# A change to a kernel

A Trainium2 kernel in raw Bass. Each change is traced through the code before it is run; then its result is given, and at the end why.

## The inputs

From the reference program:

~~~python
kernel_name = 'mk_gnn_resnorm_d1_gnn_r8_1375a5'
_drawn_inputs = setup_inputs
def setup_inputs(seed: int=0):
    np.random.seed(seed)
    _w = jnp.asarray
    def _rec_inputs():
        import jax
        import jax.numpy as jnp
        _gk = jax.random.key(seed)
        x = -0.000202 + 1 * jax.random.normal(jax.random.fold_in(_gk, 1), (6250, 128), jnp.float32)
        _s = jax.random.randint(jax.random.fold_in(_gk, 2), (50000,), 0, 6250, jnp.int32)
        _d = jax.random.randint(jax.random.fold_in(_gk, 3), (50000,), 0, 6250, jnp.int32)
        _loop = jnp.arange(6250, dtype=jnp.int32)
        src = jnp.concatenate([_s, _d, _loop])
        dst = jnp.concatenate([_d, _s, _loop])
        _o = jnp.argsort(dst, stable=True)
        src = src[_o]
        dst = dst[_o]
        edge_type_40 = jax.random.randint(jax.random.fold_in(_gk, 13), (106250,), 0, 40, jnp.int32)
        return (x, src, dst, edge_type_40)
    x, src, dst, edge_type_40 = _rec_inputs()
    def _L0_gnn_setup():
        import jax, jax.numpy as jnp
        import numpy as np
        N, E, D, R = (6250, 200000, 128, 40)
        DIFFUSION_STEPS = 1
        key = jax.random.key(seed)
        ks = jax.random.split(key, 8)
        return {'h': jax.random.normal(ks[0], (N, D), dtype=jnp.float32), 'rFeatures': jax.random.normal(ks[1], (R, D), dtype=jnp.float32), 'relation_weights': jax.random.normal(ks[2], (R, D, D), dtype=jnp.float32) * (1.0 / np.sqrt(D)), 'loop_weight': jax.random.normal(ks[3], (D, D), dtype=jnp.float32) * (1.0 / np.sqrt(D)), 'norm': jax.random.uniform(ks[4], (N, 1), dtype=jnp.float32), 'edge_src': jax.random.randint(ks[5], (E,), 0, N, dtype=jnp.int32), 'edge_dst': jax.random.randint(ks[6], (E,), 0, N, dtype=jnp.int32), 'edge_type': jax.random.randint(ks[7], (E,), 0, R, dtype=jnp.int32)}
    _L0_gnn_all = _L0_gnn_setup()
    _L0_gnn_in = {k: v for k, v in _L0_gnn_all.items() if k in ('rFeatures', 'relation_weights', 'loop_weight')}
    del _L0_gnn_all
    return {'x': x, 'src': src, 'dst': dst, 'edge_type_40': edge_type_40, 'L0_gnn_rFeatures': _L0_gnn_in['rFeatures'], 'L0_gnn_relation_weights': _L0_gnn_in['relation_weights'], 'L0_gnn_loop_weight': _L0_gnn_in['loop_weight']}
def setup_inputs(seed=0):
    import zlib
    import numpy as np
    out = dict(_drawn_inputs(seed))
    spreads = {}
    factors = {}
    for name, (base, spread) in spreads.items():
        noise = np.random.default_rng([zlib.crc32(name.encode()), seed]).standard_normal(out[name].shape)
        drawn = base * np.exp(spread * noise) if base else spread * noise
        out[name] = jnp.asarray(drawn.astype(out[name].dtype))
    for name, factor in factors.items():
        out[name] = (out[name] * factor).astype(out[name].dtype)
    return out
~~~

## The kernel

This version passes the check below. Parts that the changes do not touch are left out, as marked.

~~~python
from contextlib import ExitStack
import concourse.bass as bass
from concourse import mybir
ALU = mybir.AluOpType
AX = mybir.AxisListType
F32 = mybir.dt.float32
BF16 = mybir.dt.bfloat16
FP16 = mybir.dt.float16
I32 = mybir.dt.int32
U8 = mybir.dt.uint8
F32R = mybir.dt.float32r
P = 128
N, E, D, R = 6250, 106250, 128, 40
EPS = 1e-05
BANK = 512
BLOCK = P
BLOCKS = -(-N // BLOCK)
LAST_ROWS = N - (BLOCKS - 1) * BLOCK
TPB = 17
TILES = BLOCKS * TPB
FULL = E // P
REST = E - FULL * P
assert TILES * P >= E
WIN = 12
COLS = R + 1
SEGS = 5
SEG = BLOCK + WIN
AHEAD = 7
BEHIND = 5
LEAD, LEAD_STEP = 17, 4
COLS_T = TILES + TPB
POS = 20
POS_LOAD = 4
ROUND_SHIFT = 10
ROUND_MULT = -(-(1 << ROUND_SHIFT) // SEGS)
assert all(b * ROUND_MULT >> ROUND_SHIFT == b // SEGS for b in range(BLOCKS + 1))
HOTS = 8
HALF = 8
HALVES = [range(0, HALF), range(HALF, TPB)]
BANKS = 6
assert AHEAD >= BANKS and HOTS > AHEAD
PAIR = 2
assert HALF % PAIR == 0
SAFE = 6
CLEAR_HEAD, CLEAR_TAIL = 8, 9
NEXT_SEG = 12
SUMS_FROM = 10
SUMS_SLOTS = 31
LAST_SHARE = 3
FIN_AT, DEG_AT = 8, 16
LN_STEPS = 9
W_LOAD = 5
W_LOADS = R // W_LOAD + 1
CHECKS = 8
CLEARS = range(0, 1), range(1, 2)
USED = -(-E // P)
RAW = 2 * TPB
RAW_SEG = SEGS - 1
GROUPS = -(-TPB // 2)
HIGH_AHEAD = 4
LOW_AHEAD = 3
LAST = BLOCKS - 1
FREE_W = 25
PAIRED = 46
SUMS = PAIRED // 2 + BLOCKS - PAIRED
PLAIN_BLOCKS = 3
PLAIN = PLAIN_BLOCKS * TPB
X_ROWS = N // P
X_LEFT = N - P * X_ROWS
STAGE = 4
STAGES = X_ROWS // STAGE + 1
assert X_ROWS % STAGE == 0
STAGE_BUFS = 8
X_BUFS = 2
STAGED_FIRST = 2
STAGED_BEFORE = 5
HIGH_AT = {0: (4, 6, 15), 1: (0, 2)}
LOW_AT = {0: (1, 2, 4, 6, 8, 16), 1: (1, 4)}
G_NODES = 448
G_CHUNKS = BLOCKS * BLOCK // G_NODES
G_RELS = 4
G_GROUPS = R // G_RELS
G_SETUP = 2
G_STEPS = 3 + R + 3 * G_CHUNKS
assert G_CHUNKS * G_NODES == BLOCKS * BLOCK and G_GROUPS * G_RELS == R
PARTS = 2
# ... lines 87 to 90 left out
def slot_at(i, k):
    return i * TPB + k
def sum_of(c):
    return c // 2 if c < PAIRED else c - PAIRED + PAIRED // 2
def blocks_of(g):
    return (2 * g, 2 * g + 1) if g < PAIRED // 2 else (g + PAIRED // 2,)
def sums_slots(g):
    if g < PAIRED // 2 - 1:
        first = slot_at(2 * g + 2, SUMS_FROM)
        return first, first + SUMS_SLOTS
    return {PAIRED // 2 - 1: (slot_at(LAST - 2, SUMS_FROM), slot_at(LAST - 1, 11)),
            PAIRED // 2: (slot_at(LAST - 1, 11), slot_at(LAST, 8)),
            PAIRED // 2 + 1: (slot_at(LAST, 9), USED)}[g]
def relations_at(slot):
    for g in range(SUMS - 1):
        first, end = sums_slots(g)
        if first <= slot < end:
            if g == SUMS - 2:
                return g, range((slot - first) * LAST_SHARE, (slot - first + 1) * LAST_SHARE)
            n, at = end - first, slot - first
            return g, range(COLS * at // n, COLS * (at + 1) // n)
    return None, range(0)
def fin_slot(c):
    return {44: slot_at(LAST - 1, 16), 45: slot_at(LAST, 5), 46: slot_at(LAST, 11)}.get(c, slot_at(c + 4, 9))
FIN_STEPS = (4, 5, 6, 7, 8, 9, 10, 11, 12, 13, 14, 16)
FIN_EVEN = {k: k - 6 for k in FIN_STEPS}
FIN_TIGHT = {4: 1, 5: 1, 6: 2, 7: 2, 8: 3, 9: 3, 10: 4, 11: 4, 12: 4, 13: 5, 14: 5, 16: 5}
FIN_FROM = {44: 1}
IN_STEPS = 47
def finish_slot(c, k):
    after = FIN_TIGHT[k] + FIN_FROM.get(c, 0) if c >= 44 else FIN_EVEN[k]
    return min(fin_slot(c) + after, BLOCKS * TPB - 1)
def finishes_at(slot):
    return [(c, k) for c in range(IN_STEPS) for k in FIN_STEPS if finish_slot(c, k) == slot]
def fin_at(slot):
    return [c for c in range(IN_STEPS) if fin_slot(c) == slot]
def copies_at(slot):
    return [g for g in range(SUMS - 2) if sums_slots(g)[1] == slot]
def bank_users():
    users = []
    for t in range(USED):
        users.append(("tile", t))
        users += [("fin", c) for c in fin_at(t)]
    return users + [("fin", LAST - 1)]
USERS = bank_users()
BANK_OF = {user: n % BANKS for n, user in enumerate(USERS)}
LAST_USER = {user: USERS[n - BANKS] for n, user in enumerate(USERS) if n >= BANKS}
def bank_of(t):
    return BANK_OF["tile", t]
def build(nc, x, src_main, src_rest, dst_main, dst_rest, type_main, type_rest, r_features, relation_w, loop_w, out):
    with ExitStack() as ctx:
        x_parts = nc.dram_tensor("x_parts", [N, PARTS * D], F32, kind="Internal").ap()
        def sb(name, shape, dt):
            return ctx.enter_context(nc.sbuf_tensor(name, shape, dt))
        def psum(name, shape, dt=F32):
            return ctx.enter_context(nc.psum_tensor(name, shape, dt))
        def sem(name):
            return ctx.enter_context(nc.semaphore(name))
        w = sb("w", [P, COLS, D], F32)
# ... lines 150 to 152 left out
        src = sb("src", [P, COLS_T], I32)
# ... lines 154 to 160 left out
        def pieces(flat):
            at = 0
            while True:
                cols = yield (flat[:, at - cols:at] if at else None)
                at += cols
                assert at <= flat.shape[1]
        def pieces_in(flat):
            made = pieces(flat)
            next(made)
            return made.send
# ... lines 171 to 174 left out
        after = piece(TILES)
# ... lines 176 to 181 left out
        piece = pieces_in(ring[:].rearrange("p r n -> p (r n)"))
        g_agg, g_cnt = piece(BLOCKS * BLOCK), piece(BLOCKS * BLOCK)
        g_rows, g_rows_t, g_msg, g_type, g_cnt_c = (piece(P) for _ in range(5))
        g_hot, g_mask, g_from = piece(G_NODES), piece(R), piece(G_CHUNKS)
        g_src = sb("g_src", [P, 1], I32)
        raw = ring[:, 0:RAW, RAW_SEG * SEG:RAW_SEG * SEG + D]
        rows = sb("rows", [P, TPB, PARTS, D], F32R)
        x_in = sb("x_in", [P, 2, STAGE, D], F32)
        x_out = sb("x_out", [P, 2, STAGE, PARTS, D], F32R)
        hot = sb("hot", [P, HOTS, R * WIN], F32R)
        hot_node = sb("hot_node", [P, TPB, WIN], BF16)
        hot_type = sb("hot_type", [P, TPB, P], BF16)
        agg_sb = sb("agg_sb", [P, 2 * BLOCK + 2], F32)
        deg = sb("deg", [P, 1], F32)
        deg_root = sb("deg_root", [P, 1], F32)
        var_eps = sb("var_eps", [P, 1], F32)
        var_root = sb("var_root", [P, 1], F32)
        norm = sb("norm", [P, 1], F32)
        h_sb = sb("h_sb", [P, D], F32)
# ... lines 201 to 208 left out
        def fin_ps(c):
            return banks[BANK_OF["fin", c]][:, 0:D]
        agg_ps = [psum(f"agg_ps{h}", [P, BANK]) for h in range(2)]
        def half_of(c):
            pair = blocks_of(sum_of(c))
            return sorted(b % SEGS for b in pair).index(c % SEGS)
        def agg_of(c):
            return agg_sb[:, half_of(c) * BLOCK:(half_of(c) + 1) * BLOCK]
        def deg_in(of, c):
            at = len(blocks_of(sum_of(c))) * BLOCK + half_of(c)
            return of[:, at:at + 1]
        ring_segs = ring[:].rearrange("p r (s n) -> p r s n", n=SEG)
        def sums_in(g, r):
            first, last = blocks_of(g)[0] % SEGS, blocks_of(g)[-1] % SEGS
            if first == last:
                return ring_segs[:, r, first:first + 1, 0:BLOCK]
            if first < last:
                return ring_segs[:, r, first:last + 1, 0:BLOCK]
            return ring_segs[:, r, last:first + 1:first - last, 0:BLOCK]
        def sums_out(g):
            n = len(blocks_of(g))
            return agg_ps[g % 2][:, 0:n * BLOCK]
# ... lines 231 to 243 left out
        src_loaded = sem("src_loaded")
# ... lines 245 to 256 left out
        staged = [sem(f"staged{b}") for b in range(STAGE_BUFS)]
# ... lines 258 to 266 left out
        g_idx = sem("g_idx")
        g_gathered = sem("g_gathered")
        g_turned = sem("g_turned")
        g_copied = sem("g_copied")
        g_products = sem("g_products")
        g_step = sem("g_step")
        g_parts = sem("g_parts")
        g_counted = sem("g_counted")
        gather_issued = sem("gather_issued")
        gathered = [sem(f"gathered{k}") for k in range(TPB)]
        types_ready = sem("types_ready")
        hot_ready = sem("hot_ready")
        tile_done = sem("tile_done")
        copied = sem("copied")
        added = sem("added")
        merged = sem("merged")
        cleared = sem("cleared")
        sums_done = sem("sums_done")
        agg_ready = sem("agg_ready")
# ... lines 286 to 291 left out
        def at_least(eng, s, v):
            if not isinstance(v, int) or v > 0:
                eng.wait_ge(s, v)
        def known(i, low):
            return not isinstance(i, int) or i >= low
        def known_less(i, high):
            return not isinstance(i, int) or i < high
        def seg_start(eng, block):
            if isinstance(block, int):
                return block % SEGS * SEG
            return eng.snap((block % SEGS) * SEG, min_val=0, max_val=(SEGS - 1) * SEG)
        def clear_ring(copy, segs):
            for s in segs:
                copy(ring[:, :, s * SEG:s * SEG + WIN], zeros[:])
                ins = copy(ring[:, :, s * SEG + BLOCK:(s + 1) * SEG], zeros[:])
            ins.then_inc(ring_zero, 1)
        def tiles_of(i):
            return min(TPB, USED - i * TPB) if isinstance(i, int) else TPB
        def gathers_into(k, t):
            return len(range(k, t + 1, TPB))
        def rows_in_tile(t):
            return min(P, E - t * P)
        def gathers_through(t):
            return t + 1
        def group_of(t):
            return t // TPB * GROUPS + t % TPB // 2
        def pair_ahead(i, k, by):
            j = k // 2 + by
            return (i, j) if j < GROUPS else (i + 1, j - GROUPS)
        def stage_rows(n):
            if n == STAGES - 1:
                return X_LEFT, 1, x[P * X_ROWS:N, :], x_parts[P * X_ROWS:N, :]
            at = slice(n * STAGE, (n + 1) * STAGE)
            return (P, STAGE, x[0:P * X_ROWS, :].rearrange("(p n) d -> p n d", n=X_ROWS)[:, at],
                    x_parts[0:P * X_ROWS, :].rearrange("(p n) c -> p n c", n=X_ROWS)[:, at])
        def stage_of(first, at, i, k):
            return first + sum(len(at[b]) for b in range(i)) + at[i].index(k)
        def stage_buf(n):
            return (n, 0) if n < STAGE_BUFS else (n % X_BUFS, (n - STAGE_BUFS) // X_BUFS + 1)
        def stage_count(b):
            return len([n for n in range(STAGES) if stage_buf(n)[0] == b])
        def stage_space(n):
            b = stage_buf(n)[0]
            p, rows_each, _, _ = stage_rows(n)
            if b < X_BUFS:
                return x_in[0:p, b, 0:rows_each], x_out[0:p, b, 0:rows_each]
            first, of = (b - X_BUFS) * 6, slice(2 * SEG, 2 * SEG + 2 * D)
            raw_rows = ring[0:p, first + STAGE:first + STAGE + STAGE // 2, of].rearrange("p m (h d) -> p m h d", d=D)
            parts = ring[0:p, first:first + STAGE, of].bitcast(F32R).rearrange("p n (c d) -> p n c d", c=PARTS)
            return raw_rows, parts
        def pair_rows(i, j):
            n = min(2 * j + 2, tiles_of(i)) - 2 * j
            at = slice(2 * j, 2 * j + n)
            if isinstance(i, int):
                start = i % 2 * TPB + 2 * j
                return at, raw[:, start:start + n]
            start = (i % 2) * TPB + 2 * j
            return at, raw[:, bass.ds(start, n)]
        def window(eng, regs, i, k):
            if k % POS_LOAD == 0:
                n = min(POS_LOAD, TPB - k)
                eng.load(regs[k:k + n], pos[i:i + 1, k:k + n])
            return eng.snap(regs[k], min_val=0, max_val=SEGS * SEG - WIN)
        def path(eng, in_order, in_general):
            eng.wait_ge(path_known, 1)
            which = eng.alloc_register(f"path_{eng.engine.name}")
            eng.load(which, general[0:1, 0:1])
            with eng.If_eq(which, 0):
                in_order()
            with eng.Else():
                in_general()
        def g_tiles(tile):
            def loop_on(eng):
                tile(0)
                with eng.Fori(1, TILES) as t:
                    tile(t)
            return loop_on
        def column(t):
            return slice(t, t + 1) if isinstance(t, int) else bass.ds(t, 1)
        def nodes(c):
            return slice(c * BLOCK, (c + 1) * BLOCK) if isinstance(c, int) else bass.ds(c * BLOCK, BLOCK)
        def g_finish(eng, step):
            step(0)
            with eng.Fori(1, BLOCKS - 2) as c:
                step(c)
            for c in range(BLOCKS - 2, BLOCKS):
                step(c)
        block = ctx.enter_context(nc.Block())
        @block.sync
        def _(sp):
            sp.dma_start(src[:, 0:TPB], src_main[:, 0:TPB]).then_inc(first_src_loaded, 16)
            for t, main in ((dst, dst_main), (typ, type_main)):
                sp.dma_start(t[:, 0:FULL], main).then_inc(edges_loaded, 16)
            sp.wait_ge(padded, 1)
            for t, rest in ((dst, dst_rest), (typ, type_rest)):
                sp.dma_start(t[0:REST, FULL:FULL + 1], rest).then_inc(edges_loaded, 16)
            def stage_load(n):
                _, rows_each, of, _ = stage_rows(n)
                b, use = stage_buf(n)
                to = stage_space(n)[0]
                if b >= X_BUFS:
                    to, of = to.rearrange("p m h d -> p m (h d)"), of.rearrange("p (m h) d -> p m (h d)", h=2)
                elif rows_each == 1:
                    to = to.rearrange("p n d -> p (n d)")
                if use:
                    sp.wait_ge(stage_low, n - X_BUFS + 1 if use > 1 else n - STAGE_BUFS + 1)
                sp.dma_start(to, of).then_inc(stage_loaded[b], 16)
            def stage_store(n):
                _, rows_each, _, to = stage_rows(n)
                of = stage_space(n)[1].bitcast(F32)
                sp.wait_ge(stage_low, n + 1)
                sp.dma_start(to, of.rearrange("p n c d -> p n (c d)") if rows_each > 1 else of.rearrange(
                    "p n c d -> p (n c d)")).then_inc(staged[stage_buf(n)[0]], 16)
            for n in range(STAGE_BUFS // 2):
                stage_load(n)
            sp.dma_start(src[:, TPB:FULL], src_main[:, TPB:FULL]).then_inc(src_loaded, 16)
            sp.dma_start(src[0:REST, FULL:FULL + 1], src_rest).then_inc(src_loaded, 16)
            for n in range(STAGE_BUFS // 2, STAGE_BUFS):
                stage_load(n)
            sp.dma_start(loop[:], loop_w).then_inc(loop_loaded, 16)
            sp.dma_start(x_blk[:], x[0:P, :]).then_inc(x_blk_loaded, 16)
            sp.wait_ge(const_done, 1)
            sp.dma_start(w[0:R, R, :], r_features).then_inc(w_loaded, 16)
            for n in range(STAGED_FIRST):
                stage_store(n)
                stage_load(n + STAGE_BUFS)
            w_v = relation_w.rearrange("r d f -> d r f")
            for r in range(FREE_W, R, W_LOAD):
                sp.dma_start(w[:, r:r + W_LOAD, :], w_v[:, r:r + W_LOAD]).then_inc(w_loaded, 16)
            sp.wait_ge(pos_ready, 1)
            def w_load(r):
                sp.dma_start(w[:, r:r + W_LOAD, :], w_v[:, r:r + W_LOAD]).then_inc(w_loaded, 16)
            def in_order():
                for n in range(STAGED_FIRST, STAGES):
                    stage_store(n)
                    if STAGE_BUFS <= n and n + X_BUFS < STAGES:
                        stage_load(n + X_BUFS)
                    if 0 <= n - 3 < FREE_W // W_LOAD:
                        w_load((n - 3) * W_LOAD)
            def g_load(t):
                if not isinstance(t, int):
                    sp.wait_ge(g_step, t * G_STEPS + G_SETUP)
                sp.dma_start(g_src[:], src[:, column(t)]).then_inc(g_idx, 16)
            def in_general():
                for r in range(0, FREE_W, W_LOAD):
                    w_load(r)
                sp.wait_ge(src_loaded, 2 * 16)
                g_tiles(g_load)(sp)
            path(sp, in_order, in_general)
        @block.gpsimd
        def _(pool):
            nc.gpsimd.memset(src[:, FULL:], 0)
            nc.gpsimd.memset(typ[:, FULL:], 0)
            nc.gpsimd.memset(dst[:, FULL:], N).then_inc(padded, 1)
            nc.gpsimd.memset(head, N)
            nc.gpsimd.memset(head_next, N).then_inc(padded, 1)
            nc.gpsimd.memset(w[:, R, :], 0.0)
            nc.gpsimd.memset(ones[:], 1.0)
            nc.gpsimd.memset(ident[:], 0.0).then_inc(const_done, 1)
            nc.gpsimd.iota(iota_i, pattern=[[1, R * WIN]], base=0, channel_multiplier=0)
            nc.gpsimd.iota(blk_i, pattern=[[0, POS]], base=0, channel_multiplier=1).then_inc(iota_done, 1)
            pool.wait_ge(const_done, 1)
            nc.gpsimd.affine_select(out=ident[:], in_=ident[:], compare_op=ALU.not_equal, fill=1.0, base=0,
                                    pattern=[[-1, P]], channel_multiplier=1).then_inc(const_done, 1)
            def gather(t):
                k = t % TPB
                at_least(pool, gathered[k], gathers_into(k, t - 1) * 16)
                n = rows_in_tile(t)
                if t >= PLAIN:
                    if t == PLAIN:
                        for b in range(STAGE_BUFS):
                            pool.wait_ge(staged[b], stage_count(b) * 16)
                    pool.wait_ge(tile_done, t - TPB + 1)
                    pool.indirect_dma_start(
                        rows[0:n, k].rearrange("p c d -> p (c d)").bitcast(F32), None, x_parts,
                        bass.IndirectOffsetOnAxis(ap=src[0:n, t:t + 1], axis=0), engine_sem=gather_issued).then_inc(
                            gathered[k], 16)
                    return
                if t >= RAW:
                    pool.wait_ge(low_done, group_of(t - RAW) + 1)
                pool.indirect_dma_start(
                    raw[:, t % RAW], None, x, bass.IndirectOffsetOnAxis(ap=src[:, t:t + 1], axis=0),
                    engine_sem=gather_issued).then_inc(gathered[k], 16)
            pool.wait_ge(first_src_loaded, 16)
            for t in range(TPB):
                gather(t)
            def in_order():
                pool.wait_ge(src_loaded, 2 * 16)
                for t in range(TPB, USED):
                    gather(t)
            def g_gather():
                pool.indirect_dma_start(g_rows, None, x, bass.IndirectOffsetOnAxis(ap=g_src[:], axis=0)).then_inc(
                    g_gathered, 16)
            def in_general():
                for k in range(TPB):
                    pool.wait_ge(gathered[k], 16)
                pool.wait_ge(g_step, G_SETUP)
                pool.wait_ge(g_idx, 16)
# ... lines 490 to 499 left out
        def _(act):
            act.wait_ge(padded, 2)
            for t, skip in ((head, 0), (head_next, 1)):
# ... lines 503 to 505 left out
                act.dma_start(t[whole_blocks:whole_blocks + 1, 0:more], dst_main[
                    0:1, skip + whole_blocks * TPB:FULL]).then_inc(heads_loaded, 16)
                act.dma_start(t[whole_blocks:whole_blocks + 1, more:more + 1], dst_rest[0:1, :]).then_inc(heads_loaded, 16)
            act.wait_ge(zeros_done, 1)
            clear_ring(nc.scalar.copy, CLEARS[1])
            def stage_high_part(n):
                b, use = stage_buf(n)
                act.wait_ge(stage_loaded[b], (use + 1) * 16)
                at_least(act, staged[b], use * 16)
                of, to = stage_space(n)
                to = to[:, :, 0]
                if b >= X_BUFS:
                    to = to.rearrange("p (m h) d -> p m h d", h=2)
                nc.scalar.copy(to, of).then_inc(stage_high, 1)
            def high(i, j):
                at, whole = pair_rows(i, j)
                for k in range(at.start, at.stop):
                    act.wait_ge(gathered[k], (i + 1) * 16)
                nc.scalar.copy(rows[:, at, 0], whole).then_inc(high_done, 1)
            for n in range(STAGE_BUFS):
                stage_high_part(n)
            regs = [act.alloc_register(f"act_pos{k}") for k in range(TPB)]
            def step(i):
                for k in range(TPB):
                    if k < tiles_of(i):
                        t = i * TPB + k
                        if k % 2 == 0:
                            ahead, j = pair_ahead(i, k, HIGH_AHEAD)
                            if ahead < PLAIN_BLOCKS:
                                high(ahead, j)
                        if i == 0 and k == 0:
                            act.wait_ge(pos_ready, 1)
                            act.wait_ge(ring_zero, len(CLEARS))
                        if k == NEXT_SEG and 1 <= i < LAST:
                            act.wait_ge(cleared, i)
                        if k in HIGH_AT.get(i, ()):
                            stage_high_part(stage_of(STAGE_BUFS, HIGH_AT, i, k))
                        start = window(act, regs, i, k)
                        act.wait_ge(tile_done, t + 1)
                        at_least(act, copied, t)
                        nc.scalar.copy(ring[:, :, bass.ds(start + 1, WIN - 1)],
                                       win_ps[bank_of(t)][:, :, 1:WIN]).then_inc(copied, 1)
                    for g in copies_at(slot_at(i, k)):
                        copy_sums(g)
                    for c, at in finishes_at(slot_at(i, k)):
                        finish(c, at)
            def copy_sums(g):
                act.wait_ge(sums_done, g + 1)
                at_least(act, fin_done, blocks_of(g)[0])
                at_least(act, ln, (blocks_of(g)[0] - 1) * LN_STEPS + 1)
                n = len(blocks_of(g)) * (BLOCK + 1)
                nc.scalar.copy(agg_sb[:, 0:n], agg_ps[g % 2][:, 0:n]).then_inc(agg_ready, 1)
# ... lines 558 to 573 left out
            def g_turn(t):
                act.wait_ge(g_turned, t + 1)
                nc.scalar.copy(g_rows_t, g_turn_ps).then_inc(g_copied, 1)
            def g_finish_step(c):
                act.wait_ge(g_step, G_SETUP + TILES * G_STEPS)
                at_least(act, fin_done, c)
                if known(c, 1):
                    act.wait_ge(ln, (c - 1) * LN_STEPS + 1)
                nc.scalar.copy(g_cnt_c, g_cnt[:, nodes(c)]).then_inc(g_counted, 1)
                act.wait_ge(sums_done, c + 1)
                nc.scalar.copy(agg_sb[:, 0:BLOCK + 1], agg_ps[0][:, 0:BLOCK + 1]).then_inc(agg_ready, 1)
                for k in FIN_STEPS:
                    finish(c, k)
            def in_general():
                g_tiles(g_turn)(act)
                g_finish(act, g_finish_step)
            def drain():
                copy_sums(SUMS - 2)
                finish(LAST - 1, 5)
                finish(LAST - 1, 10)
                finish(LAST - 1, 12)
                finish(LAST - 1, 16)
                finish(LAST, 5)
                act.wait_ge(sums_done, SUMS)
                act.wait_ge(fin_done, LAST)
                nc.scalar.copy(agg_sb[:, 0:LAST_ROWS], last_agg_ps).then_inc(agg_ready, 1)
                finish(LAST, 12)
                finish(LAST, 16)
            def in_order():
                for j in range(HIGH_AHEAD):
                    high(0, j)
                for i in range(BLOCKS):
                    step(i)
                drain()
# ... lines 608 to 610 left out
        def _(dve):
            done = [0]
            def chain(ins):
                done[0] += 1
                ins.then_inc(meta, 1)
                dve.wait_ge(meta, done[0])
            def stage_low_part(n):
                dve.wait_ge(stage_high, n + 1)
                of, parts = stage_space(n)
                high_part, low_part = (parts[:, :, part] for part in range(PARTS))
                if stage_buf(n)[0] >= X_BUFS:
                    high_part, low_part = (part.rearrange("p (m h) d -> p m h d", h=2) for part in (high_part, low_part))
                nc.vector.tensor_tensor(low_part, of, high_part.bitcast(F32), ALU.subtract).then_inc(stage_low, 1)
            nc.vector.memset(zeros[:], 0.0).then_inc(zeros_done, 1)
            nc.vector.memset(hot_type[:, :, R:], 0.0).then_inc(types_padded, 1)
            dve.wait_ge(iota_done, 1)
            nc.vector.tensor_copy(iota[:], iota_i)
            dve.wait_ge(zeros_done, 1)
            clear_ring(nc.vector.tensor_copy, CLEARS[0])
            dve.wait_ge(edges_loaded, 4 * 16)
            nc.vector.tensor_copy(typ_f[:], typ)
            chain(nc.vector.tensor_copy(dst_f[:], dst))
            for n in range(STAGED_FIRST):
# ... lines 634 to 672 left out
            nc.vector.scalar_tensor_tensor(out=pos[:, tiles], in0=rounds[:, tiles], scalar=-float(SEGS * SEG),
                                           in1=head_off[:, tiles], op0=ALU.mult, op1=ALU.add).then_inc(pos_ready, 1)
            dve.wait_ge(const_done, 2)
            dve.wait_ge(loop_loaded, 16)
            nc.vector.tensor_tensor(loop[:], loop[:], ident[:], ALU.add).then_inc(loop_done, 1)
            regs = [dve.alloc_register(f"dve_pos{k}") for k in range(TPB)]
            def low(i, j):
                at, whole = pair_rows(i, j)
                dve.wait_ge(high_done, i * GROUPS + j + 1)
                nc.vector.tensor_tensor(rows[:, at, 1], whole, rows[:, at, 0].bitcast(F32), ALU.subtract).then_inc(low_done, 1)
            def one_hot(t, buffer):
                nc.vector.tensor_scalar(hot[:, buffer], iota[:], key_f[:, column(t)], None, ALU.is_equal).then_inc(
                    hot_ready, 1)
            def types_span(i, h):
                ks, t = HALVES[h], i * TPB + HALVES[h][0]
                n = len(ks)
                ts = slice(t, t + n) if isinstance(t, int) else bass.ds(t, n)
                return n, ts, slice(ks[0], ks[0] + n)
            def one_hot_nodes(i, h):
                n, ts, at = types_span(i, h)
                nc.vector.tensor_tensor(
                    hot_node[:, at], iota[:, 0:WIN].unsqueeze(1).to_broadcast([P, n, WIN]),
                    rel_f[:, ts].unsqueeze(2).to_broadcast([P, n, WIN]), ALU.is_equal)
            def one_hot_types(i, h):
                n, ts, at = types_span(i, h)
                nc.vector.tensor_tensor(
                    hot_type[:, at, 0:R], iota[:, 0:R].unsqueeze(1).to_broadcast([P, n, R]),
                    typ_f[:, ts].unsqueeze(2).to_broadcast([P, n, R]), ALU.is_equal).then_inc(types_ready, 1)
            def finish(c, k, degs, ps, n=P):
                if k == 4:
                    nc.vector.tensor_scalar(deg[0:n], degs[0:n], 1.0, None, ALU.max).then_inc(ln, 1)
# ... lines 704 to 731 left out
            def merge(i, tiles):
                dve.wait_ge(added, i * TPB + SAFE if tiles else USED)
                if not tiles:
                    dve.wait_ge(copied, USED)
                head, tail = seg_start(dve, i - 1), seg_start(dve, i - 2)
                nc.vector.tensor_tensor(
                    ring[:, :, bass.ds(head, WIN)], ring[:, :, bass.ds(head, WIN)],
                    ring[:, :, bass.ds(tail + BLOCK, WIN)], ALU.add).then_inc(merged, 1)
            def clear_wait(i):
                c = i + 1 - SEGS
                if i == 1:
                    for b in range(X_BUFS, STAGE_BUFS):
                        dve.wait_ge(staged[b], 16)
                if i + 1 == RAW_SEG:
                    dve.wait_ge(low_done, PLAIN_BLOCKS * GROUPS)
                if c >= 0:
                    dve.wait_ge(merged, c + 1)
                    dve.wait_ge(sums_done, sum_of(c) + 1)
            def clear_head(i):
                clear_wait(i)
                at = (i + 1) % SEGS * SEG
                nc.vector.tensor_copy(ring[:, :, at:at + WIN], zeros[:])
            def clear_tail(i):
                at = (i + 1) % SEGS * SEG + BLOCK
                nc.vector.tensor_copy(ring[:, :, at:at + WIN], zeros[:]).then_inc(cleared, 1)
            def step(i):
                for k in range(TPB):
                    if i >= 2 and k == SAFE:
                        merge(i, True)
                    if k < tiles_of(i):
                        t = i * TPB + k
                        if k % 2 == 0:
                            ahead, j = pair_ahead(i, k, LOW_AHEAD)
                            if ahead < PLAIN_BLOCKS:
                                low(ahead, j)
                        if k == 3:
                            one_hot_nodes(i, 1)
                        if k == 4:
                            one_hot_types(i, 1)
                        if k == 11 and i < LAST:
                            one_hot_nodes(i + 1, 0)
                        if k == 13 and i < LAST:
                            one_hot_types(i + 1, 0)
                        if k == CLEAR_HEAD and 1 <= i < LAST:
                            clear_head(i)
                        if k == CLEAR_TAIL and 1 <= i < LAST:
                            clear_tail(i)
                        if k in LOW_AT.get(i, ()):
                            stage_low_part(stage_of(STAGED_BEFORE, LOW_AT, i, k))
                        start = window(dve, regs, i, k)
                        dve.wait_ge(copied, t + 1)
                        at_least(dve, added, t)
                        if k == NEXT_SEG and 1 <= i < LAST:
                            dve.wait_ge(cleared, i)
                        a = ring[:, :, bass.ds(start, 1)]
                        last = min(t + max(BEHIND, LEAD - t // LEAD_STEP), USED - 1)
                        dve.wait_ge(gather_issued, gathers_through(last))
                        nc.vector.tensor_tensor(a, a, win_ps[bank_of(t)][:, :, 0:1], ALU.add).then_inc(added, 1)
                        if t + AHEAD < USED:
                            one_hot(t + AHEAD, (t + AHEAD) % HOTS)
                    for c, at in finishes_at(slot_at(i, k)):
                        if at == 4:
                            dve.wait_ge(agg_ready, sum_of(c) + 1)
                        finish(c, at, deg_in(agg_sb, c), fin_ps(c))
            def drain():
                merge(LAST + 1, False)
                dve.wait_ge(agg_ready, sum_of(LAST - 1) + 1)
                for k in FIN_STEPS:
                    finish(LAST - 1, k, deg_in(agg_sb, LAST - 1), fin_ps(LAST - 1))
                dve.wait_ge(last_counted, 1)
                for k in FIN_STEPS:
                    finish(LAST, k, last_deg_ps, last_fin_ps, LAST_ROWS)
            def in_order():
                one_hot_nodes(0, 0)
                one_hot_types(0, 0)
                for t in range(AHEAD):
                    one_hot(t, t % HOTS)
                    if t % 2 == 1:
                        low(0, t // 2)
                        stage_low_part(STAGED_FIRST + t // 2)
                dve.wait_ge(pos_ready, 1)
                dve.wait_ge(ring_zero, len(CLEARS))
                for i in range(BLOCKS):
                    step(i)
                drain()
            def g_tile(t):
                n = [t * G_STEPS + G_SETUP]
                def then(ins):
                    n[0] = n[0] + 1
                    ins.then_inc(g_step, 1)
                    dve.wait_ge(g_step, n[0])
                then(nc.vector.tensor_scalar(g_mask, iota[:, 0:R], typ_f[:, column(t)], None, ALU.is_equal))
                then(nc.vector.tensor_scalar(g_type, iota[:, 0:P], typ_f[:, column(t)], None, ALU.is_equal))
                then(nc.vector.tensor_scalar(g_from, iota[:, 0:G_CHUNKS], -float(G_NODES), dst_f[:, column(t)], ALU.mult,
                                             ALU.add))
                for r in range(R):
                    if r % G_RELS == 0:
                        dve.wait_ge(g_products, t * G_GROUPS + r // G_RELS + 1)
                    product = g_prod_ps[:, r % G_RELS * D:(r % G_RELS + 1) * D]
                    if r == 0:
                        then(nc.vector.tensor_scalar(g_msg, product, g_mask[:, 0:1], None, ALU.mult))
                    else:
                        then(nc.vector.scalar_tensor_tensor(out=g_msg, in0=product, scalar=g_mask[:, r:r + 1], in1=g_msg,
                                                            op0=ALU.mult, op1=ALU.add))
                for q in range(G_CHUNKS):
                    then(nc.vector.tensor_scalar(g_hot, iota[:, 0:G_NODES], g_from[:, q:q + 1], None, ALU.is_equal))
                    dve.wait_ge(g_parts, t * G_CHUNKS + q + 1)
                    at = slice(q * G_NODES, (q + 1) * G_NODES)
                    then(nc.vector.tensor_tensor(g_agg[:, at], g_agg[:, at], g_agg_ps, ALU.add))
                    then(nc.vector.tensor_tensor(g_cnt[:, at], g_cnt[:, at], g_cnt_ps, ALU.add))
            def g_finish_step(c):
                dve.wait_ge(agg_ready, c + 1)
                for k in FIN_STEPS:
                    finish(c, k, g_deg, g_fin_ps)
            def in_general():
                for b in range(STAGE_BUFS):
                    dve.wait_ge(stage_loaded[b], 2 * 16 if b < STAGED_FIRST else 16)
                dve.wait_ge(stage_high, STAGE_BUFS)
                for n in range(STAGED_FIRST):
                    dve.wait_ge(staged[n], 16)
                dve.wait_ge(pos_ready, 1)
                dve.wait_ge(ring_zero, len(CLEARS))
                for k in range(TPB):
                    dve.wait_ge(gathered[k], 16)
                nc.vector.memset(g_agg, 0.0).then_inc(g_step, 1)
                nc.vector.memset(g_cnt, 0.0).then_inc(g_step, 1)
# ... lines 858 to 862 left out
        def _(pe):
# ... lines 864 to 870 left out
            pe.wait_ge(broken_done, 1)
            nc.tensor.matmul(broken_ps, ones[:, 0:1], broken[:], start=True, stop=True).then_inc(broken_summed, 1)
            pe.wait_ge(types_padded, 1)
            def tile(i, k):
# ... lines 875 to 878 left out
                    pair = range(t, i * TPB + min(k + PAIR, tiles_of(i)))
                    before = [LAST_USER["tile", n] for n in pair if ("tile", n) in LAST_USER]
                    pe.wait_ge(hot_ready, pair[-1] + 1)
                    at_least(pe, added, max([n + 1 for user, n in before if user == "tile"], default=0))
                    at_least(pe, ln, max([c * LN_STEPS + 3 for user, c in before if user == "fin"], default=0))
                    for n in pair:
                        nc.tensor.matmul(banks[bank_of(n)][:, R * WIN:COLS * WIN], hot_type[:, n % TPB],
                                         hot_node[:, n % TPB], start=True, stop=True)
                if not known_less(i, PLAIN_BLOCKS) or not isinstance(i, int):
                    pe.wait_ge(gathered[k], gathers_into(k, t) * 16)
                elif k % 2 == 0:
                    pe.wait_ge(low_done, i * GROUPS + k // 2 + 1)
                of = rows[:, k]
                for part in range(PARTS):
                    ins = nc.tensor.matmul(banks[bank_of(t)][:, 0:R * WIN], of[:, part], hot[:, t % HOTS],
                                           start=False, stop=(part == PARTS - 1), skip_group_check=True)
                if k % 2 == 1 or k == tiles_of(i) - 1:
                    ins.then_inc(tile_done, 2 if k % 2 == 1 else 1)
            def relations(rs, g):
                if 0 in rs:
                    pe.wait_ge(merged, blocks_of(g)[-1])
                    if g == 0:
# ... lines 901 to 910 left out
            def finish_sums(c):
                pe.wait_ge(agg_ready, sum_of(c) + 1)
                kind, n = LAST_USER["fin", c]
                assert kind == "tile"
                pe.wait_ge(added, n + 1)
                if c == 0:
                    pe.wait_ge(loop_done, 1)
                nc.tensor.matmul(fin_ps(c), agg_of(c), loop[:], start=True, stop=True).then_inc(fin_done, 1)
            def step(i):
                for k in range(tiles_of(i)):
                    tile(i, k)
                    for c in fin_at(slot_at(i, k)):
                        finish_sums(c)
                    g, rs = relations_at(slot_at(i, k))
                    relations(rs, g)
            def drain():
                first, end = sums_slots(SUMS - 2)
                relations(range((end - first) * LAST_SHARE, COLS), SUMS - 2)
                seg = LAST % SEGS * SEG
                pe.wait_ge(merged, LAST)
                for r in range(COLS):
                    if r == FIN_AT:
                        finish_sums(LAST - 1)
                    if r == DEG_AT:
                        nc.tensor.matmul(last_deg_ps[0:LAST_ROWS], ring[:, R, seg:seg + LAST_ROWS], ones[:, 0:1],
                                         start=True, stop=True).then_inc(last_counted, 1)
                    ins = nc.tensor.matmul(last_agg_ps, w[:, r, :], ring[:, r, seg:seg + LAST_ROWS], start=(r == 0),
                                           stop=(r == COLS - 1))
                ins.then_inc(sums_done, 1)
                pe.wait_ge(agg_ready, SUMS)
                nc.tensor.matmul(last_fin_ps[0:LAST_ROWS], agg_sb[:, 0:LAST_ROWS], loop[:], start=True,
                                 stop=True).then_inc(fin_done, 1)
            def g_tile(t):
                pe.wait_ge(g_gathered, (t + 1) * 16)
                nc.tensor.transpose(g_turn_ps, g_rows, ident[:]).then_inc(g_turned, 1)
                pe.wait_ge(g_copied, t + 1)
                for j in range(G_GROUPS):
                    at_least(pe, g_step, t * G_STEPS + G_SETUP + 3 + j * G_RELS)
                    nc.tensor.matmul(g_prod_ps[:], g_rows_t,
                                     w[:, j * G_RELS:(j + 1) * G_RELS, :].rearrange("p r f -> p (r f)"),
                                     start=True, stop=True).then_inc(g_products, 1)
                for q in range(G_CHUNKS):
                    pe.wait_ge(g_step, t * G_STEPS + G_SETUP + 3 + R + 3 * q + 1)
                    nc.tensor.matmul(g_agg_ps, g_msg, g_hot, start=True, stop=True)
                    nc.tensor.matmul(g_cnt_ps, g_type, g_hot, start=True, stop=True).then_inc(g_parts, 1)
            def g_finish_step(c):
                pe.wait_ge(g_step, G_SETUP + TILES * G_STEPS)
# ... lines 958 to 960 left out
                nc.tensor.matmul(g_sums_ps, w[:, R, :], g_cnt[:, nodes(c)], start=True, stop=False)
                nc.tensor.matmul(g_sums_ps, ident[:], g_agg[:, nodes(c)], start=False, stop=True).then_inc(sums_done, 1)
                pe.wait_ge(agg_ready, c + 1)
                if known(c, 1):
                    pe.wait_ge(ln, (c - 1) * LN_STEPS + 3)
                else:
                    pe.wait_ge(loop_done, 1)
                nc.tensor.matmul(g_fin_ps, agg_sb[:, 0:BLOCK], loop[:], start=True, stop=True).then_inc(fin_done, 1)
            def in_general():
                pe.wait_ge(w_loaded, W_LOADS * 16)
                g_tiles(g_tile)(pe)
                g_finish(pe, g_finish_step)
            def in_order():
                for i in range(BLOCKS):
                    step(i)
                drain()
            path(pe, in_order, in_general)
_OUT = (N, D)
def kernel(x, src, dst, edge_type_40, L0_gnn_rFeatures, L0_gnn_relation_weights, L0_gnn_loop_weight):
    import numpy as np
    import concourse.bacc as bacc
    from concourse.bass_utils import run_bass_kernel_spmd
    nc = bacc.Bacc("TRN2", target_bir_lowering=False, num_devices=1)
    arrays = {"x": np.ascontiguousarray(x)}
    for name, a in (("src", src), ("dst", dst), ("type", edge_type_40)):
        a = np.asarray(a)
        arrays[f"{name}_main"] = np.ascontiguousarray(a[:FULL * P].reshape(FULL, P).T)
        arrays[f"{name}_rest"] = np.ascontiguousarray(a[FULL * P:].reshape(REST, 1))
    arrays["r_features"] = np.ascontiguousarray(L0_gnn_rFeatures)
    arrays["relation_w"] = np.ascontiguousarray(L0_gnn_relation_weights)
    arrays["loop_w"] = np.ascontiguousarray(L0_gnn_loop_weight)
    args = [nc.dram_tensor(k, a.shape, mybir.dt.from_np(a.dtype), kind="ExternalInput").ap() for k, a in arrays.items()]
    out = nc.dram_tensor("out", _OUT, F32, kind="ExternalOutput").ap()
    build(nc, *args, out)
    r = run_bass_kernel_spmd(nc, [arrays], core_ids=[0])
    return r.results[0]["out"]
~~~

## The check

Each version is built for the chip and then run in the instruction-level simulator with its race detector on. The run must end, and the outputs must be finite and agree with the reference within bounds. A version can fail by a data race, a semaphore race, a deadlock, NaN or inf, wrong values, a read of memory that it has not written, or a refusal by the build. The simulator fills memory that was never written with NaN and refuses most reads of bytes that still belong to an earlier tile. The race detector takes semaphore waits and drains, with what follows from them, as order. Queue order serves between TensorE's matmuls and transposes, except in the row-tile case below; on another engine it does not order a compute instruction's write after an earlier compute instruction's read, whatever the distance. It also counts as data races, when nothing orders them, two engines on one PSUM bank and 32-partition quadrant, reads included; two matmuls from different row tiles of one tiling mode into one bank and quadrant; and two Pool instructions in which different Q7 cores both read or both write the same 16 partitions, the cores being counted from each operand's start partition. A wait on an engine's compute instruction covers its earlier compute instructions. Most reads of SBUF or PSUM bytes last written under another tensor's name are refused, padding included.

## Change 1, to the kernel above

~~~diff
--- before.py
+++ after.py
@@ -31,6 +31,7 @@
 COLS_T = TILES + TPB
 POS = 20
 POS_LOAD = 4
+ROW_LOAD = 32
 ROUND_SHIFT = 10
 ROUND_MULT = -(-(1 << ROUND_SHIFT) // SEGS)
 assert all(b * ROUND_MULT >> ROUND_SHIFT == b // SEGS for b in range(BLOCKS + 1))
@@ -65,6 +66,10 @@
 SUMS = PAIRED // 2 + BLOCKS - PAIRED
 PLAIN_BLOCKS = 3
 PLAIN = PLAIN_BLOCKS * TPB
+ROW_TILE = 6
+BY_ROW = [(7 + 5 * j) * TPB + ROW_TILE for j in range(9)] + [-(-E // P) - 1]
+BY_ROW_BUFS = 8
+ROW_BYTES = 2 * D * 4
 X_ROWS = N // P
 X_LEFT = N - P * X_ROWS
 STAGE = 4
@@ -137,7 +142,7 @@
 LAST_USER = {user: USERS[n - BANKS] for n, user in enumerate(USERS) if n >= BANKS}
 def bank_of(t):
     return BANK_OF["tile", t]
-def build(nc, x, src_main, src_rest, dst_main, dst_rest, type_main, type_rest, r_features, relation_w, loop_w, out):
+def build(nc, x, src_main, src_by_tile, src_rest, dst_main, dst_rest, type_main, type_rest, r_features, relation_w, loop_w, out):
     with ExitStack() as ctx:
         x_parts = nc.dram_tensor("x_parts", [N, PARTS * D], F32, kind="Internal").ap()
         def sb(name, shape, dt):
@@ -188,6 +193,10 @@
         rows = sb("rows", [P, TPB, PARTS, D], F32R)
         x_in = sb("x_in", [P, 2, STAGE, D], F32)
         x_out = sb("x_out", [P, 2, STAGE, PARTS, D], F32R)
+        by_row = x_out.rearrange("p h n c d -> p (h n) c d")
+        by_row_src = sb("by_row_src", [len(BY_ROW), P], I32)
+        by_row_at = sb("by_row_at", [len(BY_ROW), P], I32)
+        x_bytes = x_parts.bitcast(U8).rearrange("n b -> (n b)").unsqueeze(0)
         hot = sb("hot", [P, HOTS, R * WIN], F32R)
         hot_node = sb("hot_node", [P, TPB, WIN], BF16)
         hot_type = sb("hot_type", [P, TPB, P], BF16)
@@ -273,6 +282,10 @@
         g_parts = sem("g_parts")
         g_counted = sem("g_counted")
         gather_issued = sem("gather_issued")
+        by_row_cleared = sem("by_row_cleared")
+        by_row_src_loaded = sem("by_row_src_loaded")
+        by_row_ready = sem("by_row_ready")
+        by_row_landed = [sem(f"by_row_landed{j}") for j in range(len(BY_ROW))]
         gathered = [sem(f"gathered{k}") for k in range(TPB)]
         types_ready = sem("types_ready")
         hot_ready = sem("hot_ready")
@@ -308,11 +321,11 @@
         def tiles_of(i):
             return min(TPB, USED - i * TPB) if isinstance(i, int) else TPB
         def gathers_into(k, t):
-            return len(range(k, t + 1, TPB))
+            return len([n for n in range(k, t + 1, TPB) if n not in BY_ROW])
         def rows_in_tile(t):
             return min(P, E - t * P)
         def gathers_through(t):
-            return t + 1
+            return t + 1 - len([n for n in BY_ROW if n <= t])
         def group_of(t):
             return t // TPB * GROUPS + t % TPB // 2
         def pair_ahead(i, k, by):
@@ -419,6 +432,10 @@
             for r in range(FREE_W, R, W_LOAD):
                 sp.dma_start(w[:, r:r + W_LOAD, :], w_v[:, r:r + W_LOAD]).then_inc(w_loaded, 16)
             sp.wait_ge(pos_ready, 1)
+            sp.wait_ge(by_row_cleared, 1)
+            for j, t in enumerate(BY_ROW):
+                of = src_by_tile[t:t + 1, :] if t < FULL else src_rest.rearrange("p o -> o p")
+                sp.dma_start(by_row_src[j:j + 1, 0:rows_in_tile(t)], of).then_inc(by_row_src_loaded, 16)
             def w_load(r):
                 sp.dma_start(w[:, r:r + W_LOAD, :], w_v[:, r:r + W_LOAD]).then_inc(w_loaded, 16)
             def in_order():
@@ -428,6 +445,23 @@
                         stage_load(n + X_BUFS)
                     if 0 <= n - 3 < FREE_W // W_LOAD:
                         w_load((n - 3) * W_LOAD)
+                sp.wait_ge(src_loaded, 2 * 16)
+                for b in range(STAGE_BUFS):
+                    sp.wait_ge(staged[b], stage_count(b) * 16)
+                sp.wait_ge(by_row_ready, 1)
+                for j, t in enumerate(BY_ROW):
+                    if j >= BY_ROW_BUFS:
+                        sp.wait_ge(tile_done, BY_ROW[j - BY_ROW_BUFS] + 1)
+                    for first in range(0, rows_in_tile(t), ROW_LOAD):
+                        ps = range(first, min(first + ROW_LOAD, rows_in_tile(t)))
+                        index = [sp.alloc_register(f"sp_row{j}_{p}") for p in ps]
+                        sp.load(index, by_row_at[j:j + 1, ps[0]:ps[-1] + 1])
+                        for p, reg in zip(ps, index):
+                            at = sp.snap(reg, donate=True)
+                            sp.dma_start(by_row[p:p + 1, j % BY_ROW_BUFS].rearrange("p c d -> p (c d)").bitcast(U8),
+                                         x_bytes[:, bass.ds(at, ROW_BYTES)]).then_inc(by_row_landed[j], 16)
+                        for reg in index:
+                            sp.free_register(reg)
             def g_load(t):
                 if not isinstance(t, int):
                     sp.wait_ge(g_step, t * G_STEPS + G_SETUP)
@@ -454,6 +488,8 @@
             nc.gpsimd.affine_select(out=ident[:], in_=ident[:], compare_op=ALU.not_equal, fill=1.0, base=0,
                                     pattern=[[-1, P]], channel_multiplier=1).then_inc(const_done, 1)
             def gather(t):
+                if t in BY_ROW:
+                    return
                 k = t % TPB
                 at_least(pool, gathered[k], gathers_into(k, t - 1) * 16)
                 n = rows_in_tile(t)
@@ -621,6 +657,7 @@
                 if stage_buf(n)[0] >= X_BUFS:
                     high_part, low_part = (part.rearrange("p (m h) d -> p m h d", h=2) for part in (high_part, low_part))
                 nc.vector.tensor_tensor(low_part, of, high_part.bitcast(F32), ALU.subtract).then_inc(stage_low, 1)
+            nc.vector.memset(by_row_src[:], 0).then_inc(by_row_cleared, 1)
             nc.vector.memset(zeros[:], 0.0).then_inc(zeros_done, 1)
             nc.vector.memset(hot_type[:, :, R:], 0.0).then_inc(types_padded, 1)
             dve.wait_ge(iota_done, 1)
@@ -813,6 +850,8 @@
                 dve.wait_ge(ring_zero, len(CLEARS))
                 for i in range(BLOCKS):
                     step(i)
+                dve.wait_ge(by_row_src_loaded, len(BY_ROW) * 16)
+                nc.vector.tensor_scalar(by_row_at[:], by_row_src[:], float(ROW_BYTES), None, ALU.mult).then_inc(by_row_ready, 1)
                 drain()
             def g_tile(t):
                 n = [t * G_STEPS + G_SETUP]
@@ -885,10 +924,16 @@
                         nc.tensor.matmul(banks[bank_of(n)][:, R * WIN:COLS * WIN], hot_type[:, n % TPB],
                                          hot_node[:, n % TPB], start=True, stop=True)
                 if not known_less(i, PLAIN_BLOCKS) or not isinstance(i, int):
-                    pe.wait_ge(gathered[k], gathers_into(k, t) * 16)
+                    if t in BY_ROW:
+                        pe.wait_ge(by_row_landed[BY_ROW.index(t)], rows_in_tile(t) * 16)
+                    else:
+                        pe.wait_ge(gathered[k], gathers_into(k, t) * 16)
                 elif k % 2 == 0:
                     pe.wait_ge(low_done, i * GROUPS + k // 2 + 1)
-                of = rows[:, k]
+                if t in BY_ROW:
+                    of = by_row[:, BY_ROW.index(t) % BY_ROW_BUFS]
+                else:
+                    of = rows[:, k]
                 for part in range(PARTS):
                     ins = nc.tensor.matmul(banks[bank_of(t)][:, 0:R * WIN], of[:, part], hot[:, t % HOTS],
                                            start=False, stop=(part == PARTS - 1), skip_group_check=True)
@@ -985,6 +1030,8 @@
     for name, a in (("src", src), ("dst", dst), ("type", edge_type_40)):
         a = np.asarray(a)
         arrays[f"{name}_main"] = np.ascontiguousarray(a[:FULL * P].reshape(FULL, P).T)
+        if name == "src":
+            arrays["src_by_tile"] = np.ascontiguousarray(a[:FULL * P].reshape(FULL, P))
         arrays[f"{name}_rest"] = np.ascontiguousarray(a[FULL * P:].reshape(REST, 1))
     arrays["r_features"] = np.ascontiguousarray(L0_gnn_rFeatures)
     arrays["relation_w"] = np.ascontiguousarray(L0_gnn_relation_weights)
~~~

### Trace

1. The hunks in order.
- Constants: `ROW_LOAD`, `ROW_TILE`, `BY_ROW` (ten tiles), `BY_ROW_BUFS`, `ROW_BYTES` = 2*128*4 = 1024.
- `build` takes `src_by_tile`.
- SBUF: `by_row`, a view of `x_out`; new `by_row_src` and `by_row_at`, int32 [10, 128]. DRAM: `x_bytes`, a uint8 view of `x_parts`.
- Semaphores: `by_row_cleared`, `by_row_src_loaded`, `by_row_ready`, ten of `by_row_landed`.
- `gathers_into` and `gathers_through` leave out the `BY_ROW` tiles.
- sync: ten index loads after `pos_ready`; at the end of `in_order`, waits and one DMA per row.
- gpsimd: `gather` returns for a `BY_ROW` tile.
- vector: a memset of `by_row_src` at the start; in `in_order`, after the loop over blocks, a wait and the multiply into `by_row_at`.
- tensor: `tile` waits on `by_row_landed` and reads `by_row` for those tiles.
- host: the `src_by_tile` array.

2. The tile list. `BLOCKS` = 49, `USED` = ceil(106250/128) = 831, `FULL` = 830, `REST` = 10. `BY_ROW` = (7+5j)*17+6: 125, 210, 295, ..., 805, and last 830. The last is block 48, k = 14, with 10 rows. All are at or above `PLAIN` = 51, so the plain copies through `raw` in blocks 0 to 2 keep their counts.

3. Pool counts. Does leaving out a gather break `gathered[6]`? For t = 142, `gathers_into(6, 141)` counts 6, 23, ..., 108: 7 gathers, so Pool waits 112, which they reach. PE for tile 142 waits 8*16 = 128, met by the gather of 142 itself. For the DVE, slot 120 has last = 125 (17 - 30 is negative, so BEHIND = 5), and `gathers_through(125)` = 126 - 1 = 125, the number issued through tile 124. At the end, 831 - 10 = 821 gathers are issued and 821 is the largest value waited for. These counts agree.

4. Index loads. Does anything read `by_row_src` unwritten? `nc.vector.memset(by_row_src[:], 0).then_inc(by_row_cleared, 1)` writes the whole tensor, and SP waits for it before the ten DMAs. Nine write full rows; the tenth writes 10 of row 9's columns, the rest being zero. The DVE wait is `len(BY_ROW) * 16` = 160, the sum of all ten increments, so no partial count is taken for completion. The memory is ordered.

5. The multiply. The largest value is 6249*1024 = 6,398,976, below 2^24, so fp32 arithmetic is exact, as the Trainium skill's VectorE page requires of integer operands. Offsets plus 1024 stay inside 6250*1024 bytes. The values suit the register loads.

6. Reuse of `x_out`. Could a row DMA land over a stage still being stored? SP first does `sp.wait_ge(staged[b], stage_count(b) * 16)` for every buffer, the completion of each store, and the stores themselves wait on `stage_low`, which covers the DVE's work on the buffers; the ACT's part precedes that through `stage_high`. Between uses, j = 8 waits `tile_done` >= 126 and j = 9 waits `tile_done` >= 211. Tile 125 is at k = 6, whose own increment is put off to k = 7 with 2, so the count passes from 125 to 127. That still covers tile 125. The view's index (h n) has 2*4 = 8 buffers, equal to `BY_ROW_BUFS`.

7. Where does `by_row_ready` rise, against where it is needed? The only increment is in the DVE's `in_order`:
`for i in range(BLOCKS): step(i)`, then `dve.wait_ge(by_row_src_loaded, len(BY_ROW) * 16)`, then the `tensor_scalar` with `.then_inc(by_row_ready, 1)`, then `drain()`. So the DVE has to issue all 49 steps before it. The only waiter is SP: `sp.wait_ge(by_row_ready, 1)`, ahead of the first row DMA. The question is whether the 49 steps can end without a row DMA.

8. Follow the first such tile. Blocks 0 to 6 (tiles 0 to 118) use gathers only. In block 7, PE issues tiles 119 to 124. Tile 124 is k = 5, odd, so `tile_done` reaches 125. At k = 6, t = 125: i = 7 is not below `PLAIN_BLOCKS` = 3, t is in `BY_ROW`, and PE does `pe.wait_ge(by_row_landed[0], 128 * 16)` = 2048. `by_row_landed[0]` is incremented only by the SP row DMAs of j = 0. Thus PE stands here until SP passes `by_row_ready`.

9. ACT at t = 125: `act.wait_ge(tile_done, t + 1)` = 126. The count is 125; the next increment comes from tile 126 on PE, behind the held wait. ACT stops with `copied` at most 125.

10. DVE at slot 125: `dve.wait_ge(copied, t + 1)` = 126. `copied` stays at 125, so the DVE stops within step(7). Steps 8 to 48 and the multiply after them are never reached; `by_row_ready` stays 0. SP stays at its wait, so `by_row_landed[0]` stays 0. The cycle is PE -> SP -> DVE -> ACT -> PE, with no other increment of any of the four semaphores.

11. Can the other path escape it? The inputs sort `dst` and the passing kernel takes its path from `general`; the lines that compute it are left out. With the in-order path, the cycle is closed as above. `in_general` uses no `by_row` data, but the in-order machinery (windows of 12 nodes, tiles padded to N) is built for sorted edges such as these, with about 17 edges a node and so 8 nodes to a tile. The in-order branch is the expected one.

12. Is anything met earlier? Build questions: a uint8 view of 1024 bytes on both sides moves one row per DMA; `sp.load` takes up to 32 registers, freed after each chunk of 32, with the last tile's chunk being 10; the new SBUF is two tensors of 512 bytes a partition. `x_out.rearrange` is called on the tensor itself and `snap` carries no bounds; the printed lines do not show that the builder objects to either. Parts of PE's `tile` are left out, but the wait for `by_row_landed` is printed whole. Before tile 125 the only new accesses that run are the memset and the ten index loads, ordered by step 4.

13. Weighing. The counts, values and buffer reuse hold. The placement of the multiply after the loop over blocks makes the DVE's increment depend on tiles that need it, on every schedule. The run is forecast to stop at tile 125, with PE, SP, ACT and DVE waiting on each other. A refusal by the builder over a register or a view is the smaller possibility that would come first.

Verdict before the run: it deadlocks (chance of passing: 3 in 100).

### Result

The version deadlocked.

~~~text
DeadlockException: Deadlock detected!
simulate(): machine quiescent with 21 timeline(s) still parked — deadlock:
  Core 0: ACT waits for PE, PE waits for SP, SP waits for DVE, DVE waits for ACT.
  The program has branches, so an instruction said to be still to come may never run.
  Core 0: ACT is stuck at I-7068 (EventSemaphore, just before kernel.py:582): tile_done (Sem180) is 125 and must be >= 126. PE I-28284 (Matmult, kernel.py:938) would add 2, but comes 4 instructions after I-28279, where PE is stuck; 373 more instructions would add to it.
  Core 0: PE is stuck at I-28279 (Matmult, kernel.py:938): by_row_landed0 (Sem151) is 0 and must be >= 2048. SP I-143 (DMACopy, kernel.py:461) would add 16, but comes 1 instruction after I-142, where SP is stuck; 127 more instructions would add to it.
  Core 0: SP is stuck at I-142 (TensorLoad, kernel.py:458): by_row_ready (S
~~~

## Trying a fix

Steps 7 to 10 found it: the message's SP wait on `by_row_ready` leaves `by_row_landed0` at 0 of 2048 and `tile_done` at 125 of 126, ACT's wait. The repair raises `by_row_ready` before the DVE's first `step`; its operands need no tile.

~~~diff
--- before.py
+++ after.py
@@ -849,8 +849,8 @@
                 dve.wait_ge(pos_ready, 1)
                 dve.wait_ge(ring_zero, len(CLEARS))
+                dve.wait_ge(by_row_src_loaded, len(BY_ROW) * 16)
+                nc.vector.tensor_scalar(by_row_at[:], by_row_src[:], float(ROW_BYTES), None, ALU.mult).then_inc(by_row_ready, 1)
                 for i in range(BLOCKS):
                     step(i)
-                dve.wait_ge(by_row_src_loaded, len(BY_ROW) * 16)
-                nc.vector.tensor_scalar(by_row_at[:], by_row_src[:], float(ROW_BYTES), None, ALU.mult).then_inc(by_row_ready, 1)
                 drain()
             def g_tile(t):
~~~

SP issues the ten index loads before its branch, needing only `pos_ready`, `by_row_cleared` and earlier work, so the DVE's earlier wait for 160 closes no new cycle. SP then needs the stage stores, which blocks 0 and 1 feed, before it can serve tile 125. Space and counts stay the same. The risk is a fault first exercised by the row DMAs: the unbounded offsets, their many increments, or reuse of `x_out`. The printed waits cover that reuse, so a pass is likely. Chance of passing: 85 in 100.

The patched version passed the check.

The run confirms that the row offsets now come in time, that all ten `BY_ROW` tiles get their rows and that the values agree; it was not run on a chip. The patch cures the fault and keeps the whole change. It adds an order that the change did not need: the DVE now waits for all ten index loads before block 0, though tile 125 in block 7 is the first to need them. No run tested the other hunks alone.

## Why change 1 failed

An increment queued behind waits that depend on it cannot come; the rule follows from the code's in-order engine streams and its semaphore waits. Before the change, tile 125's rows came from a Pool gather, whose `tile_done` wait asked for 109, a count that earlier tiles supply, so no consumer waited on work that its own tile had to release. A chip running the failing program would hang too, since these are the program's own semaphore waits (not run there).

The trace in hindsight. Steps 7 to 10 decided it and hold. Step 11 leaned on left-out lines for the path taken; the message's waits show that the in-order path ran. Step 12's doubt over the builder is settled: the failing version was built and ran as far as tile 125, and the patched version keeps the same register loads and views. The reuse of `x_out` and the counts of steps 3 to 6 ran to the end only in the patched version, which the check accepted.

To carry over. When a new producer is placed in an engine's stream, list the waits ahead of it there and check that none depends, directly or through the other engines, on the semaphore that it raises. Here tile 125 in block 7 was the first to need it, while the producer stood after all 49 blocks.
